# A change to a kernel

A Trainium2 kernel in raw Bass. Each change is traced through the code before it is run; then its result is given, and at the end why.

## The inputs

The reference program's inputs, by name, type and shape:

~~~text
x: float32 [2, 256, 256]
ctx_768: float32 [2, 4096, 192]
mask_BxS_bf1: bool [2, 256]
mask_BxS2_bf1: bool [2, 4096]
L0_xattn_Wq: float32 [256, 256]
L0_xattn_bq: float32 [256]
L0_xattn_Wk: float32 [192, 256]
L0_xattn_bk: float32 [256]
L0_xattn_Wv: float32 [192, 256]
L0_xattn_bv: float32 [256]
L0_xattn_Wo: float32 [256, 256]
L0_xattn_bo: float32 [256]
L0_attn_Uq: float32 [8, 32, 32]
L0_attn_Vq: float32 [8, 32, 32]
L0_attn_bq: float32 [8, 32]
L0_attn_Uk: float32 [8, 32, 32]
L0_attn_Vk: float32 [8, 32, 32]
L0_attn_bk: float32 [8, 32]
L0_attn_Uv: float32 [8, 32, 32]
L0_attn_Vv: float32 [8, 32, 32]
L0_attn_bv: float32 [8, 32]
L0_ffn_gate_w: float32 [16, 256]
L0_ffn_w1: float32 [16, 256, 128]
L0_ffn_w3: float32 [16, 256, 128]
L0_ffn_w2: float32 [16, 128, 256]
L1_xattn_Wq: float32 [256, 128]
L1_xattn_Wk: float32 [192, 128]
L1_xattn_Wv: float32 [192, 256]
L1_xattn_W_film_in: float32 [256, 512]
L1_xattn_b_film_in: float32 [512]
L1_xattn_W_film_out: float32 [256, 512]
L1_xattn_b_film_out: float32 [512]
L1_xattn_g_norm_in: float32 [256]
L1_xattn_b_norm_in: float32 [256]
L1_xattn_g_norm_out: float32 [256]
L1_xattn_b_norm_out: float32 [256]
L1_xattn_g_ffn: float32 [256]
L1_xattn_b_ffn: float32 [256]
L1_xattn_W1: float32 [256, 1024]
L1_xattn_b1: float32 [1024]
L1_xattn_W2: float32 [1024, 256]
L1_xattn_b2: float32 [256]
L1_xattn_log_dt: float32 [256]
L1_xattn_A_re: float32 [256, 64]
L1_xattn_A_im: float32 [256, 64]
L1_xattn_C_re: float32 [256, 64]
L1_xattn_C_im: float32 [256, 64]
L1_xattn_D_skip: float32 [256]
L1_xattn_mod_gate: float32 []
L1_attn_W_Q: float32 [8, 256, 32]
L1_attn_W_K: float32 [8, 256, 32]
L1_attn_W_V: float32 [8, 256, 32]
L1_attn_W_G: float32 [256, 256]
L1_attn_W_O: float32 [256, 256]
L1_attn_gn_weight: float32 [256]
L1_attn_gn_bias: float32 [256]
L1_ffn_W: float32 [32, 256, 256]
L1_ffn_b: float32 [32, 256]
L1_ffn_ids: int32 [8]
L1_ffn_weights: float32 [8]
~~~

## The kernel

This version passes the check below. Parts that the changes do not touch are left out, as marked.

~~~python
import math
import numpy as np
import concourse.bass as bass
from concourse import mybir
F32 = mybir.dt.float32
BF16 = mybir.dt.bfloat16
F32R = mybir.dt.float32r
I32 = mybir.dt.int32
U8 = mybir.dt.uint8
BYTES = {F32: 4, F32R: 4, BF16: 2, I32: 4, U8: 1}
ALU = mybir.AluOpType
ACT = mybir.ActivationFunctionType
AX = mybir.AxisListType
P = 128
D = 256
DC = 192
DCM = DC - P
NB = 2
S = 256
T = NB * S
NT = T // P
# ... lines 22 to 32 left out
NROW = NSTK * D0 + 1
EPS = 1e-5
class Flag:
    def __init__(self, sem, base):
        self.sem, self.base, self.n = sem, base, 0
    def up(self, ins, by=1):
        self.n += by
        return ins.then_inc(self.sem, by)
    def at(self, n):
        return self.sem, self.base + n
class Steps:
    def __init__(self, eng, own):
        self.eng, self.own, self.last = eng, own, None
    def do(self, ins, flag=None):
        flag = flag or self.own
        flag.up(ins)
        self.last = flag
    def wait(self):
        if self.last:
            self.eng.wait_ge(*self.last.at(self.last.n))
    def then(self, ins, flag=None):
        self.do(ins, flag)
        self.wait()
def constants():
    w = 2 * np.pi * (np.arange(S)[None, :] + 0.5) * np.arange(S)[:, None] / (2 * S)
    dft = np.stack([np.cos(w), np.sin(w), np.cos(w).T / S, np.sin(w).T / S]).astype(np.float32)
# ... lines 59 to 61 left out
    scale = base ** (pos / base_len)
# ... lines 63 to 65 left out
    tabs = []
# ... lines 67 to 71 left out
def build(nc, ins, out):
    pe, act, dve, pool, sp = nc.tensor, nc.scalar, nc.vector, nc.gpsimd, nc.sync
    END = nc.sbuf_usable_end // 32 * 32
    marks, flags, idle = [], [], []
    spot = [-(-nc.sbuf_base // 32) * 32]
    def sb(name, shape, dt=F32):
        size = -(-math.prod(shape[1:]) * BYTES[dt] // 32) * 32
        spot[0] += size
        assert spot[0] <= END, (name, spot[0] - END)
        return nc.alloc_sbuf_tensor_at(name, shape, dt, offset=spot[0] - size)
    def phase_begins(at=None):
        marks.append(spot[0])
        spot[0] = spot[0] if at is None else at
        flags.append([])
    def phase_ends():
        nc.all_engine_barrier()
        spot[0] = marks.pop()
        idle.extend((f.sem, f.base + f.n) for f in flags.pop())
    def flag(name):
        f = Flag(*idle.pop(0)) if idle else Flag(nc.alloc_semaphore(name), 0)
        flags[-1].append(f)
        return f
    def run(*programs):
        with nc.allow_non_contiguous_dma(reason="short vectors and small transposed weights"):
            for program in programs:
                program()
    def row(name):
        return ins[name].rearrange("(a n) -> a n", a=1)
    def halves(name):
        return ins[name].rearrange("(k p) n -> p k n", p=P)
    phase_begins()
    bank = nc.alloc_psum_tensor("bank", [P, 8, 512], F32)
    ident = sb("ident", [P, P])
    identb = sb("identb", [P, P], BF16)
    ones = sb("ones", [P, 512])
# ... lines 107 to 109 left out
    xT = sb("xT", [P, 2, T])
# ... lines 111 to 115 left out
    ln_var, ln_root, ln_made = flag("ln_var"), flag("ln_root"), flag("ln_made")
    turned, xT_made = flag("turned"), flag("xT_made")
    proj_made, x_added = flag("proj_made"), flag("x_added")
    vec = Steps(dve, flag("vec"))
# ... lines 120 to 129 left out
        ident_made.up(pool.affine_select(out=ident[:, :], in_=ident[:, :], compare_op=ALU.not_equal, fill=1.0,
                                         base=0, pattern=[[-1, P]], channel_multiplier=1))
    run(start_sync, start_pool, start_vector)
    def norm_stats(src):
        for i in range(NT):
            vec.do(dve.bn_stats(stats[:, i, :], src[:, i, :]))
        vec.wait()
        for i in range(NT):
            vec.do(dve.bn_aggr(mv[:, i, :], stats[:, i, :]))
        vec.wait()
# ... lines 140 to 152 left out
    def turn_tensor(src, banks=(0, 1)):
        for kt in range(2):
# ... lines 155 to 157 left out
    def turn_scalar(k, banks=(0, 1)):
        for kt in range(2):
            act.wait_ge(*turned.at(2 * k + kt + 1))
# ... lines 161 to 179 left out
    spot[0] = END - 8 * 32 * (LA + LB) * 4
    Ap = [sb(f"Ap{c}", [P, 4, LA, 32]) for c in "ri"]
    Bp = [sb(f"Bp{c}", [P, 4, LB, 32]) for c in "ri"]
    spot[0] = below
# ... lines 184 to 190 left out
    s4_in, wch_made, s4_turned, s4T_made, rabs_made = (flag(n) for n in (
        "s4_in", "wch_made", "s4_turned", "s4T_made", "rabs_made"))
# ... lines 193 to 214 left out
        for dst, src in zip(wch, (are, aim)):
# ... lines 216 to 226 left out
        for k, src in enumerate(s4_src):
# ... lines 228 to 234 left out
        for k, dst in enumerate(s4_dst):
# ... lines 236 to 283 left out
        for name, at, n in WEIGHTS:
# ... lines 285 to 317 left out
            s4_in.up(act.dma_start(tile[:, :, :], ins["L1_xattn_" + n].rearrange("(t p) n -> p t n", p=P)), 16)
# ... lines 319 to 418 left out
    def keys_tensor():
# ... lines 420 to 428 left out
        def turn_tokens(kt):
            if kt == 0:
                pe.wait_ge(*ln_made.at(4))
# ... lines 432 to 478 left out
    NP_, HALF_P = NH // 2, P // 2
# ... lines 480 to 611 left out
    def heads_tensor():
        def max_step(p, u):
# ... lines 614 to 622 left out
            for a in range(2):
                rows = slice(HALF_P * a, HALF_P * a + NROW)
# ... lines 625 to 643 left out
        def scores(p, j):
            at = UNITS * p + 2 * j
            if j == 0:
                pe.wait_ge(*max_read.at(place[p, "rows"] + 1))
            if at >= 2:
                pe.wait_ge(*p_made.at(at - 1))
            for c in range(2):
                k0 = (2 * j + c) * P
                for a in range(2):
                    rows = slice(HALF_P * a, HALF_P * a + NROW)
# ... lines 654 to 679 left out
        for at in range(place[1, LEAD - 1] + 1):
# ... lines 681 to 771 left out
    HA, DA = 8, 32
# ... lines 773 to 802 left out
    def low_tensor():
# ... lines 804 to 812 left out
        pe.wait_ge(*ln_made.at(4 * 2))
# ... lines 814 to 867 left out
    def low_scalar():
# ... lines 869 to 872 left out
        for k in range(2):
            act.wait_ge(*low_up.at(2 + k + 1))
            if k == 0:
                act.wait_ge(*lowb_in.at(48))
                act.wait_ge(*lowq_scaled.at(1))
                qk_made[1].up(act.activation(qk["q"][:, 1, :], bank[:, 6, :], ACT.Identity, bias=lowb[:, 0, 1:2],
                                          scale=float(DA) ** -0.5))
            else:
                qk_made[1].up(act.activation(qk["k"][:, 1, :], bank[:, 7, :], ACT.Identity, bias=lowb[:, 1, 1:2]))
        for i in range(NT):
            act.wait_ge(*mA_made.at(i + 1))
            for m in range(2):
                if i:
                    act.wait_ge(*sA_turned.at(2 * i + m - 1))
                for h in range(4):
                    sA_made.up(act.activation(sA[:, 4 * m + h, :], bank[:, h, m * S:(m + 1) * S], ACT.Exp,
                                              bias=mA[:, 4 * m + h:4 * m + h + 1]))
    def low_vector():
# ... lines 891 to 895 left out
        vec.wait()
# ... lines 897 to 899 left out
        for k, c in enumerate("qk"):
# ... lines 901 to 924 left out
        def divide(u):
# ... lines 926 to 929 left out
            vec.then(dve.tensor_tensor(oA[:, :, :], o[:, :, 0:DA],
                                       rA[:, :].rearrange("p (h a) -> p h a", a=1).to_broadcast([P, 4, DA]), ALU.mult), oA_read)
# ... lines 932 to 941 left out
    run(low_pool, low_sync, low_vector, low_scalar, low_tensor)
    phase_ends()
    NE, FI, TOP, PAD = 16, 128, 4, 4
    phase_begins()
# ... lines 946 to 955 left out
    gate = [sb(f"gate{j}", [P, T]) for j in range(2)]
    hid = [sb(f"hid{j}", [P, T]) for j in range(2)]
    w_in = [flag(f"w_in{i}") for i in range(4)]
    gate_in, gw_turned, gwT_made, lg_made, nm_made, prob_made, gu_made, gate_done, hid_done, y_made, y_added = (
        flag(n) for n in ("gate_in", "gw_turned", "gwT_made", "lg_made", "nm_made", "prob_made", "gu_made", "gate_done",
                          "hid_done", "y_made", "y_added"))
    def moe_sync():
        gate_in.up(sp.dma_start(gwr[:, :], ins["L0_ffn_gate_w"]), 16)
        for e in range(NE):
            if e >= 4:
                sp.wait_ge(*y_made.at(e - 3))
            for k, w in enumerate((ins["L0_ffn_w1"], ins["L0_ffn_w3"])):
                w_in[e % 4].up(sp.dma_start(w13[e % 4][:, k, :, :], w[e].rearrange("(k p) i -> p k i", p=P)), 16)
            w_in[e % 4].up(sp.dma_start(w2e[e % 4][:, :], ins["L0_ffn_w2"][e]), 16)
    def moe_tensor():
        pe.wait_ge(*ln_made.at(4 * 3))
        turn_tensor(tokens_of(xn))
        pe.wait_ge(*gate_in.at(16))
        for kt in range(2):
            t = pe.transpose(bank[:, 2, kt * NE:(kt + 1) * NE], gwr[:, kt * P:(kt + 1) * P], ident[0:NE, 0:NE])
# ... lines 976 to 978 left out
        for i in range(NT):
            for kt in range(2):
                t = pe.matmul(bank[:, 3, i * NE:(i + 1) * NE], xT[:, kt, i * P:(i + 1) * P], gwT[:, kt, :],
                              start=(kt == 0), stop=(kt == 1))
        lg_made.up(t)
        def up(e):
            j = e % 2
            pe.wait_ge(*w_in[e % 4].at(48 * (e // 4 + 1)))
            if e >= 2:
                pe.wait_ge(*hid_done.at(e - 1))
            for k in range(2):
                for kt in range(2):
                    t = pe.matmul(bank[:, 2 * j + k, :], w13[e % 4][:, k, kt, :], xT[:, kt, :], start=(kt == 0), stop=(kt == 1))
            gu_made.up(t)
# ... lines 993 to 1007 left out
    def moe_scalar():
# ... lines 1009 to 1011 left out
        for i in range(NT):
            prob_made.up(act.activation(prob[:, i, 0:NE], lg[:, i, :], ACT.Exp, bias=nm[:, i:i + 1], accum_out=den[:, i:i + 1]))
# ... lines 1014 to 1018 left out
    def moe_vector():
# ... lines 1020 to 1026 left out
        for k in range(PAD):
            vec.do(dve.memset(prob[:, :, NE + k:NE + k + 1], -1.0 - k))
        vec.then(dve.reciprocal(den[:, :], den[:, :]))
        for i in range(NT):
            vec.do(dve.tensor_scalar(prob[:, i, 0:NE], prob[:, i, 0:NE], den[:, i:i + 1], None, ALU.mult))
        vec.wait()
        for i in range(NT):
            vec.do(dve.max(best[:, i, :], prob[:, i, :]))
        vec.wait()
        for k in range(PAD):
            vec.do(dve.memset(best[:, :, TOP + k:TOP + k + 1], -1.0 - k))
        vec.wait()
        for i in range(NT):
            vec.do(dve.match_replace(rest[:, i, :], best[:, i, :], prob[:, i, :], 0.0))
        vec.then(dve.tensor_reduce(den[:, :], best[:, :, 0:TOP], AX.X, ALU.add))
        vec.do(dve.reciprocal(den[:, :], den[:, :]))
        vec.then(dve.tensor_tensor(weight[:, :, :], prob[:, :, 0:NE], rest[:, :, 0:NE], ALU.subtract))
        for i in range(NT):
            vec.do(dve.tensor_scalar(weight[:, i, :], weight[:, i, :], den[:, i:i + 1], None, ALU.mult))
        vec.wait()
# ... lines 1047 to 1066 left out
    run(moe_sync, moe_vector, moe_scalar, moe_tensor)
    phase_ends()
    H1, D1, KTOP = 4, 32, 32
    phase_begins()
    xt = sb("xt", [P, NT, D])
    xh = sb("xh", [P, NT, D])
    c0T = [sb("c0T1", [P, T]), sb("c0T2", [DCM, T])]
    Kf = sb("Kf", [P, 2, 2, D])
    phase_begins()
    tabs = sb("tabs", [P, 4, 2, S])
    KT = sb("KT", [P, 2, D])
    wq1 = sb("wq1", [P, 2, P])
    m8 = sb("m8", [NB, S2], U8)
# ... lines 1080 to 1085 stand in the diff
    wq1_in, mask_in, tabs_in, q1_made, q1_split, q1_stored, mrow_made = (flag(n) for n in (
        "wq1_in", "mask_in", "tabs_in", "q1_made", "q1_split", "q1_stored", "mrow_made"))
    K_made, kst_act, kst_dve, K_stored, KT_in, Kf_made, Kf_copied = (flag(n) for n in (
        "K_made", "kst_act", "kst_dve", "K_stored", "KT_in", "Kf_made", "Kf_copied"))
# ... lines 1090 to 1095 stand in the diff
        for b in range(NB):
            q1_stored.up(sp.dma_start(q1_parts_d[b * P:(b + 1) * P, :, :], q1p[:, :, b * S:(b + 1) * S]), 16)
        sp.wait_ge(*mrow_made.at(1))
        q1_stored.up(sp.dma_start(mask_d, mrow[:, :]), 16)
        sp.wait_ge(*kst_act.at(4))
        sp.wait_ge(*kst_dve.at(4))
        for q in range(4):
            for t in range(2):
                at = t * P + q * 32
                K_stored.up(sp.dma_start(K_d.rearrange("(a b) d -> b a d", b=LB)[:, :, at:at + 32],
# ... lines 1106 to 1112 stand in the diff
        pe.wait_ge(*wq1_in.at(16))
        pe.wait_ge(*xT_made.at(10))
        for kt in range(2):
            t = pe.matmul(bank[:, 2, :], wq1[:, kt, :], xT[:, kt, :], start=(kt == 0), stop=(kt == 1))
        q1_made.up(t)
        pe.wait_ge(*powers_made.at(1))
        for t_ in range(2):
            hs = slice(t_ * NSTATE, (t_ + 1) * NSTATE)
            for g in range(32):
                at = (t_ * 32 + g) * LA
                for c in range(2):
                    for q in range(4):
# ... lines 1125 to 1130 stand in the diff
        pe.wait_ge(*kst_dve.at(4))
        for c in range(2):
            for ft in range(2):
                for lt in range(2):
                    t = pe.matmul(bank[:, 4 + c, ft * D:(ft + 1) * D], tabs[:, c, lt, ft * P:(ft + 1) * P], KT[:, lt, :],
                                  start=(lt == 0), stop=(lt == 1))
            Kf_made.up(t)
    kp = bank[:, 4:8, :].rearrange("p c n -> p (c n)").rearrange("p (t g a) -> p t g a", t=2, g=32)
    def prep_scalar():
        norm_scalar(3)
        turn_scalar(4)
        norm_scalar(4)
        act.wait_ge(*K_made.at(1))
# ... lines 1144 to 1149 stand in the diff
    def prep_vector():
        norm_vector(xt, x)
        vec.wait()
        norm_vector(xh, xt)
        dve.wait_ge(*q1_made.at(1))
        vec.then(dve.tensor_scalar(q1f[:, :], bank[:, 2, :], 1.0 / math.sqrt(D1), None, ALU.mult))
        split3_vector(lambda k: q1p[:, k, :], q1f[:, :], q1r[:, :], q1_split)
        dve.wait_ge(*mask_in.at(16))
        mrow_made.up(dve.tensor_scalar(mrow[:, :], m8[:, :], 1e18, -1e18, ALU.mult, ALU.add))
        dve.wait_ge(*K_made.at(1))
# ... lines 1160 to 1167 stand in the diff
    NG = S2 // GC
    HALF = S2 // 2
    NQ = 8
# ... lines 1171 to 1180 stand in the diff
    spare = sb("spare", [P, S2])
    below = sb("below", [P, S2], BF16)
    minus = sb("minus", [P, P], BF16)
    cand = sb("cand", [P, NG, 8])
    cleft = sb("cleft", [P, NG * 8])
# ... lines 1186 to 1192 left out
    cn = [sb(f"cn{j}", [P, 4, DC]) for j in range(2)]
    aT = [xT[:, j, :].rearrange("p (c q) -> p c q", c=4) for j in range(2)]
    c0 = xn[:, :, 0:DC]
    tm8 = sb("tm8", [P, NT], U8)
    tmask = sb("tmask", [P, NT])
    ctxn_d = ins["ctx_768"].rearrange("b (c p) d -> b p c d", p=P)
# ... lines 1199 to 1202 left out
    s_made, s_taken, sel, over_made, over_summed, over_in, exact, picked = (flag(n) for n in (
        "s_made", "s_taken", "sel", "over_made", "over_summed", "over_in", "exact", "picked"))
# ... lines 1205 to 1213 left out
    LATE = NTL - 2
    def turns(s):
        return int(2 <= s < NTL + 2), int(s + 1 < NTL)
# ... lines 1217 to 1220 left out
    def nth_cut(t, k):
        return pieces_before(t + 2) + sum(turns(t + 2)) * k
# ... lines 1223 to 1225 left out
    def best_sync():
        def load_keys(b, h):
            if b:
                sp.wait_ge(*s_made.at(nth_cut(H1 + h, 3) + 1))
            kd = k1_parts_d[b * P + h * D1:b * P + (h + 1) * D1, :, :]
            for s, part in enumerate((0, 1, 2, 0)):
# ... lines 1232 to 1234 left out
        mask1_in.up(sp.dma_start(mq[0:2 * NB, :], mask_d.rearrange("b (a n) -> (b a) n", a=2)), 16)
        qd = q1_parts_d.rearrange("(m d) s q -> d m s q", d=D1)
        for s, part in enumerate((0, 0, 0, 2)):
# ... lines 1238 to 1242 left out
        tm_in.up(sp.dma_start(tm8[:, :], ins["mask_BxS_bf1"].rearrange("b (t p) -> p (b t)", p=P)), 16)
        next_keys = {2: 0, 4: 1, 7: 2, 10: 3}
        for at in range(NQ * NGRP):
            if at in next_keys:
                load_keys(1, next_keys[at])
# ... lines 1248 to 1253 stand in the diff
            q = slice(qt * P, (qt + 1) * P)
            b0 = 2 * (nth % 3)
            if nth >= 3:
                pe.wait_ge(*s_taken.at(nth - 2))
            keys = [slice((2 * k + c) * 512, (2 * k + c + 1) * 512) for c in range(2)]
# ... lines 1259 to 1266 left out
            s_made.up(m)
# ... lines 1268 to 1272 left out
        def cut_score(t, k):
            pe.wait_ge(*below_made.at(4 * t + k + 1))
            piece(t, k, nth_cut(t, k), True)
        def sum_over(t):
# ... lines 1277 to 1280 left out
            over_summed.up(pe.matmul(bank[0:1, 6, 0:1], over[:, :], ones[:, 0:1], start=True, stop=True))
        def turn_quad(grp, n):
# ... lines 1283 to 1289 left out
            pe.wait_ge(*over_in.at(min(NTL, 4 * grp + 6 + (n >= 2) + (n >= 5))))
            for c in range(4):
                k0 = (4 * n + c) * P
                m = pe.transpose(bank[:, 6, c * P:(c + 1) * P], total[grp % 3][:, k0:k0 + P], ident[:, :])
            total_turned.up(m)
        def weigh_quad(grp, n):
# ... lines 1296 to 1300 left out
            for c in range(4):
                m = pe.matmul(bank[:, 7, grp % 2 * 256:grp % 2 * 256 + DC], aT[at % 2][:, c, :], cn[at % 2][:, c, :],
                              start=(n == 0 and c == 0), stop=(n == NQ - 1 and c == 3))
            c0_made.up(m)
        pe.wait_ge(*consts_made.at(2 * NB + 1))
# ... lines 1306 to 1309 left out
        for s in range(NTL + 2):
            for k in range(4):
                if s >= 2:
                    cut_score(s - 2, k)
                if s + 1 < NTL:
                    score(s + 1, k)
                if k == 0 and 1 <= s <= NTL:
# ... lines 1317 to 1328 left out
        for k, (lo, n) in enumerate(((0, P), (P, DCM))):
            for i in range(NT):
                if k == 0:
                    pe.wait_ge(*c0_masked.at(i + 1))
                m = pe.transpose(bank[0:n, 4 + k, i * P:(i + 1) * P], c0[:, i, lo:lo + n], ident[:, :])
            c0_turned.up(m)
    def best_scalar():
        def copy_scores(t, k):
            nth = nth_piece(t, k)
            b0 = 2 * (nth % 3)
            act.wait_ge(*s_made.at(nth + 1))
# ... lines 1340 to 1343 left out
            s_taken.up(act.copy(home(t)[:, k * 1024:(k + 1) * 1024], bank[:, b0:b0 + 2, :].rearrange("p c n -> p (c n)")))
        def sum_best(t):
            j = t % 2
            act.wait_ge(*picked.at(t + 1))
            e_summed.up(act.activation(etop[:, :], top[j][:, :], ACT.Exp, bias=ntop[:, j:j + 1], accum_out=ssum[:, j:j + 1]))
        def log_sum(t):
            j = t % 2
            act.wait_ge(*e_summed.at(t + 1))
            lsum_made.up(act.activation(lsum[:, j:j + 1], ssum[:, j:j + 1], ACT.Ln, scale=float(H1)))
        def exp_bias(t):
            j = t % 2
            act.wait_ge(*lsum_made.at(t + 1))
            ebias_made.up(act.activation(ebias[:, j:j + 1], lsum[:, j:j + 1], ACT.Identity, bias=ntop[:, j:j + 1], scale=-1.0))
        def mark_below(t, k):
            if t:
                act.wait_ge(*s_made.at(nth_cut(t - 1, k) + 1))
            part = slice(k * 1024, (k + 1) * 1024)
            below_made.up(act.activation(below[:, part], home(t)[:, part], ACT.Relu, bias=steep_thr[:, t % 2:t % 2 + 1],
                                         scale=-STEEP))
        def exps(t, k):
            nth = nth_cut(t, k)
# ... lines 1365 to 1367 left out
            act.wait_ge(*s_made.at(nth + 1))
            s_taken.up(act.activation(home(t)[:, k * 1024:(k + 1) * 1024], bank[:, b0:b0 + 2, :].rearrange("p c n -> p (c n)"),
                                      ACT.Exp, bias=ebias[:, t % 2:t % 2 + 1]))
        def copy_quad(grp, n):
# ... lines 1372 to 1375 left out
            aT_made.up(act.copy(xT[:, at % 2, :], bank[:, 6, :]))
# ... lines 1377 to 1379 left out
        for s in range(NTL + 2):
            for k in range(4):
                if s >= 2:
                    exps(s - 2, k)
                if s + 1 < NTL:
                    copy_scores(s + 1, k)
                if 1 <= s <= NTL:
# ... lines 1387 to 1397 left out
        for k, n in enumerate((P, DCM)):
            act.wait_ge(*c0_turned.at(k + 1))
            c0T_made.up(act.copy(c0T[k][:, :], bank[0:n, 4 + k, :]))
    def best_vector():
# ... lines 1402 to 1406 left out
        def take8(dst, src, left, done):
            dve.wait_ge(*done.at(done.n))
            done.up(dve.max(dst, src))
            dve.wait_ge(*done.at(done.n))
            done.up(dve.match_replace(left, dst, src, LOW))
# ... lines 1412 to 1445 left out
        def add_late(t, k):
            part = slice(k * 1024, (k + 1) * 1024)
            dve.wait_ge(*s_taken.at(nth_cut(t, k) + 1))
# ... lines 1449 to 1453 left out
        def copy_c0(grp):
# ... lines 1455 to 1457 left out
            c0_copied.up(dve.tensor_copy(c0[:, grp, :], bank[:, 7, grp % 2 * 256:grp % 2 * 256 + DC]))
            dve.wait_ge(*c0_copied.at(grp + 1))
            c0_masked.up(dve.tensor_scalar(c0[:, grp, :], c0[:, grp, :], tmask[:, grp:grp + 1], None, ALU.mult))
        for r in range(2 * NB):
            consts_made.up(dve.tensor_copy(pick[r][:, :], identb[:, r:r + 1].to_broadcast([P, P])))
# ... lines 1463 to 1465 left out
        for s in range(NTL + 2):
            for k in range(4):
                if s < NTL:
                    candidates(s, k)
                if k == 0 and 1 <= s <= NTL:
                    over_to_sbuf(s - 1)
                if k == (s < NTL) and 1 <= s <= NTL:
                    settle(s - 1)
                if s >= NTL:
                    add_late(s - 2, k)
            if s < NTL:
# ... lines 1477 to 1480 left out
    def best_pool():
# ... lines 1482 to 1484 left out
        for t in range(LATE):
# ... lines 1486 to 1488 left out
            for k in range(4):
                part = slice(k * 1024, (k + 1) * 1024)
                pool.wait_ge(*s_taken.at(nth_cut(t, k) + 1))
                if added.n >= 4:
                    pool.wait_ge(*added.at(added.n - 3))
# ... lines 1494 to 1648 stand in the diff
    NQD = 2 * NB
    KA = 8
    phase_begins()
    wr_ = {c: sb(f"wr_{c}", [P, 2, D]) for c in "QKVGO"}
    wsw = {c: sb(f"wsw_{c}", [P, 2, D]) for c in "QK"}
    rtab = sb("rtab", [P, 4, 2, S])
    rmask = sb("rmask", [P, 3, P])
    gnv = sb("gnv", [P, 2, D])
    qkr = {c: sb(f"qkr_{c}", [P, 2, T]) for c in "QK"}
    rtmp = sb("rtmp", [P, T])
# ... lines 1659 to 1681 left out
    def ret_sync():
        for c in "QKV":
            for k in range(2):
                ret_in.up(sp.dma_start(wr_[c][:, k, :].rearrange("p (h e) -> p h e", h=HR),
                                       ins["L1_attn_W_" + c][:, k * P:(k + 1) * P, :].rearrange("h p e -> p h e")), 16)
        for c in "GO":
            ret_in.up(sp.dma_start(wr_[c][:, :, :], halves("L1_attn_W_" + c)), 16)
        for k in range(4):
            ret_in.up(sp.dma_start(rtab[:, k, :, :], ins["rotary"][k].rearrange("(t p) n -> p t n", p=P)), 16)
        for k, n in enumerate(("weight", "bias")):
            ret_in.up(sp.dma_start(gnv[:, k, :], row("L1_attn_gn_" + n).to_broadcast([P, D])), 16)
        ids_in.up(sp.dma_start(ids[:, :], row("L1_ffn_ids")), 16)
        ids_in.up(sp.dma_start(wts[:, :], row("L1_ffn_weights").to_broadcast([P, KA])), 16)
        sp.wait_ge(*ids_in.at(32))
        for k in range(KA):
            a = sp.value_load(ids[0:1, k:k + 1], min_val=0, max_val=31)
            wsel_in.up(sp.dma_start(wsel[:, k, :, :], ins["L1_ffn_W"][bass.ds(a, 1), :, :]
                                    .rearrange("a (t p) d -> p (a t) d", p=P)), 16)
            wsel_in.up(sp.dma_start(bsel[:, k, :], ins["L1_ffn_b"][bass.ds(a, 1), :]), 16)
# ... lines 1701 to 1703 left out
    def ret_pool():
# ... lines 1705 to 1711 left out
        for k, dst in enumerate((gnw, gnb)):
            gn_made.up(pool.tensor_tensor(dst[:, :, :], gr[:, :, :], gnv[:, k:k + 1, :].to_broadcast([P, NT, D]), ALU.mult))
    def ret_tensor():
        pe.wait_ge(*ln_made.at(4 * 8))
# ... lines 1716 to 1719 left out
        for n, c in enumerate("QK"):
            for m in range(2):
                if n:
                    pe.wait_ge(*rot_done.at(m + 1))
                for k, w in enumerate((wr_[c], wsw[c])):
                    for kt in range(2):
                        t = pe.matmul(bank[:, 2 * m + k, :], w[:, kt, m * P:(m + 1) * P], xT[:, kt, :],
                                      start=(kt == 0), stop=(kt == 1))
                rot_made.up(t)
        for i in range(NT):
            for k, c in enumerate("VG"):
                for kt in range(2):
                    t = pe.matmul(bank[:, 4 + i, k * D:(k + 1) * D], xT[:, kt, i * P:(i + 1) * P], wr_[c][:, kt, :],
                                  start=(kt == 0), stop=(kt == 1))
            vg_made.up(t)
        def scores(n):
# ... lines 1736 to 1738 left out
            for lo, w, at in ((0, 2 * P, 0), (P, P, 2 * P)):
                for h in range(4):
                    r = slice(h * DR, (h + 1) * DR)
                    t = pe.matmul(bank[:, h, at:at + w], qkr["K"][r, m, b * S + lo:b * S + lo + P],
                                  qkr["Q"][r, m, b * S + lo:b * S + lo + w], start=True, stop=True)
            r_scored.up(t)
        def weigh(n):
            b, m = n // 2, n % 2
            pe.wait_ge(*r_masked.at(n + 1))
            for h in range(4):
                cols = slice((4 * m + h) * DR, (4 * m + h + 1) * DR)
                s = sR[n % 2]
                vv = [vr[:, b * 2 + kt, cols] for kt in range(2)]
# ... lines 1752 to 1764 left out
        for kt in range(2):
            for ot in range(2):
                t = pe.transpose(bank[:, 2 + kt, ot * P:(ot + 1) * P], wmix[:, ot, kt * P:(kt + 1) * P], ident[:, :])
            mix_turned.up(t)
        pe.wait_ge(*yr_made.at(NB))
        turn_tensor(lambda i, kt: flat(yr, i)[:, kt * P:(kt + 1) * P])
        pe.wait_ge(*xT_made.at(16))
        project_tensor(xT, wr_["O"], None, 4)
        pe.wait_ge(*ln_made.at(4 * 9))
# ... lines 1774 to 1776 left out
        project_tensor(xT, wmT, bmix[0:1, :], 4)
    def ret_scalar():
        norm_scalar(7)
        turn_scalar(6)
        for i in range(NT):
            act.wait_ge(*vg_made.at(i + 1))
            vg_copied.up(act.copy(vr[:, i, :], bank[:, 4 + i, 0:D]))
            vg_copied.up(act.activation(gr[:, i, :], bank[:, 4 + i, D:2 * D], ACT.Silu))
        act.preload_act_table_set("sqrt_and_others")
        for b in range(NB):
            act.wait_ge(*r_weighed.at(2 * (b + 1)))
            yr_copied.up(act.copy(yr[:, 2 * b:2 * b + 2, :, :].rearrange("p t h d -> p t (h d)"), bank[:, 4 + 2 * b:6 + 2 * b, 0:D]))
            act.wait_ge(*gv_made.at(b + 1))
            gv_root.up(act.sqrt(gv[:, 2 * b:2 * b + 2, :], gv[:, 2 * b:2 * b + 2, :]))
        for kt in range(2):
            act.wait_ge(*mix_turned.at(kt + 1))
            wmT_made.up(act.copy(wmT[:, kt, :], bank[:, 2 + kt, 0:D]))
# ... lines 1794 to 1796 left out
    def ret_vector():
# ... lines 1798 to 1816 left out
        for n, c in enumerate("QK"):
            for m in range(2):
                dve.wait_ge(*rot_made.at(2 * n + m + 1))
                ctab, stab = (rtab[:, 2 * n + k, m:m + 1, :].to_broadcast([P, NB, S]) for k in range(2))
                turned_q, raw_c, raw_s, part = (a.rearrange("p (b s) -> p b s", b=NB) for a in (
# ... lines 1822 to 1827 left out
        for n in range(NQD):
# ... lines 1829 to 1831 left out
            r_masked.up(dve.tensor_tensor(sR[n % 2][:, :, :, :].rearrange("p h c q -> p h (c q)"), bank[:, 0:4, 0:3 * P],
                                          rmask[:, :, :].rearrange("p (a c) q -> p a (c q)", a=1).to_broadcast([P, 4, 3 * P]),
# ... lines 1834 to 1856 left out
        vec.wait()
# ... lines 1858 to 1881 left out
~~~

## The check

Each version is built for the chip and then run in the instruction-level simulator with its race detector on. The run must end, and the outputs must be finite and agree with the reference within bounds. A version can fail by a data race, a semaphore race, a deadlock, NaN or inf, wrong values, a read of memory that it has not written, or a refusal by the build. The simulator fills memory that was never written with NaN and refuses most reads of bytes that still belong to an earlier tile.

## Change 1, to the kernel above

~~~diff
--- before.py
+++ after.py
@@ -1080,6 +1080,14 @@
     mrow = sb("mrow", [NB, S2], BF16)
     q1f, q1r, q1p = sb("q1f", [P, T]), sb("q1r", [P, T]), sb("q1p", [P, 3, T], BF16)
     kst = sb("kst", [P, LA, 2, 32])
+    wv1, wv2 = sb("wv1", [P, D]), sb("wv2", [DCM, D])
+    film = sb("film", [P, 2, 2, 2 * D])
+    wvT = sb("wvT", [P, 2, DC])
+    wvf1, wvf2 = sb("wvf1", [P, 2, 2 * D]), sb("wvf2", [DCM, 2, 2 * D])
+    norm_in = sb("norm_in", [P, 2, D])
+    wvf_d = nc.dram_tensor("wvf_d", [DC, 2, 2 * D], F32).ap()
+    film_in, wv_turned, wvT_made, wvf_made, wvf_copied, wvf_stored, norm_in_in = (flag(n) for n in (
+        "film_in", "wv_turned", "wvT_made", "wvf_made", "wvf_copied", "wvf_stored", "norm_in_in"))
     mask_d = nc.dram_tensor("mask_d", [NB, S2], BF16).ap()
     q1_parts_d = nc.dram_tensor("q1_parts_d", [NB * P, 3, S], BF16).ap()
     K_d = nc.dram_tensor("K_d", [S, D], F32).ap()
@@ -1090,6 +1098,12 @@
     def prep_sync():
         wq1_in.up(sp.dma_start(wq1[:, :, :], halves("L1_xattn_Wq")), 16)
         mask_in.up(sp.dma_start(m8[:, :], ins["mask_BxS2_bf1"]), 16)
+        film_in.up(sp.dma_start(wv1[:, :], ins["L1_xattn_Wv"][0:P, :]), 16)
+        film_in.up(sp.dma_start(wv2[:, :], ins["L1_xattn_Wv"][P:DC, :]), 16)
+        for k, n in enumerate(("in", "out")):
+            film_in.up(sp.dma_start(film[:, k, :, :], halves("L1_xattn_W_film_" + n)), 16)
+        for k, n in enumerate(("g_norm_in", "b_norm_in")):
+            norm_in_in.up(sp.dma_start(norm_in[:, k, :], row("L1_xattn_" + n).to_broadcast([P, D])), 16)
         for k in range(2):
             tabs_in.up(sp.dma_start(tabs[:, k, :, :], ins["dft"][k].rearrange("(t p) n -> p t n", p=P)), 16)
         sp.wait_ge(*q1_split.at(1))
@@ -1106,7 +1120,11 @@
                                          kst[32 * q:32 * q + LB, :, t, :]), 16)
         sp.wait_ge(*K_stored.at(16 * 8))
         KT_in.up(sp.dma_start(KT[:, :, :], K_d.rearrange("(t p) d -> p t d", p=P)), 16)
+        sp.wait_ge(*wvf_copied.at(4))
+        wvf_stored.up(sp.dma_start(wvf_d[0:P], wvf1[:, :, :]), 16)
+        wvf_stored.up(sp.dma_start(wvf_d[P:DC], wvf2[:, :, :]), 16)
         sp.wait_ge(*q1_stored.at(48))
+        sp.wait_ge(*wvf_stored.at(32))
     def prep_tensor():
         pe.wait_ge(*ln_made.at(4 * 4))
         turn_tensor(tokens_of(xt))
@@ -1125,6 +1143,20 @@
                         t = pe.matmul(bank[32 * q:32 * q + LB, 4 + at // 512, at % 512:at % 512 + LA],
                                       Bp[c][hs, q, :, g], Ap[c][hs, q, :, g], start=(c == 0), stop=(c == 1))
         K_made.up(t)
+        pe.wait_ge(*film_in.at(64))
+        for kt in range(2):
+            pe.transpose(bank[:, 3, kt * DC:kt * DC + P], wv1[:, kt * P:(kt + 1) * P], ident[:, :])
+            t = pe.transpose(bank[:, 3, kt * DC + P:(kt + 1) * DC], wv2[:, kt * P:(kt + 1) * P], ident[0:DCM, 0:DCM])
+        wv_turned.up(t)
+        pe.wait_ge(*wvT_made.at(1))
+        for rows, at, n in ((slice(0, P), 0, 0), (slice(P, DC), P, 1)):
+            for k in range(2):
+                if n:
+                    pe.wait_ge(*wvf_copied.at(k + 1))
+                for kt in range(2):
+                    t = pe.matmul(bank[0:rows.stop - rows.start, k, :], wvT[:, kt, rows], film[:, k, kt, :],
+                                  start=(kt == 0), stop=(kt == 1))
+                wvf_made.up(t)
         pe.wait_ge(*KT_in.at(16))
         pe.wait_ge(*tabs_in.at(32))
         pe.wait_ge(*kst_act.at(4))
@@ -1144,6 +1176,12 @@
         for q in range(4):
             rows = slice(32 * q, 32 * q + LB)
             kst_act.up(act.copy(kst[rows, :, 0, :].rearrange("p a g -> p g a"), kp[rows, 0, :, :]))
+        act.wait_ge(*wv_turned.at(1))
+        wvT_made.up(act.copy(wvT[:, :, :].rearrange("p k c -> p (k c)"), bank[:, 3, 0:2 * DC]))
+        for n, (dst, rows) in enumerate(((wvf1, P), (wvf2, DCM))):
+            for k in range(2):
+                act.wait_ge(*wvf_made.at(2 * n + k + 1))
+                wvf_copied.up(act.copy(dst[:, k, :], bank[0:rows, k, :]))
         for c in range(2):
             act.wait_ge(*Kf_made.at(c + 1))
             Kf_copied.up(act.copy(Kf[:, c, :, :].rearrange("p f d -> p (f d)"), bank[:, 4 + c, :]))
@@ -1160,8 +1198,13 @@
         for q in range(4):
             rows = slice(32 * q, 32 * q + LB)
             kst_dve.up(dve.tensor_copy(kst[rows, :, 1, :].rearrange("p a g -> p g a"), kp[rows, 1, :, :]))
+        dve.wait_ge(*norm_in_in.at(32))
+        for i in range(NT):
+            vec.then(dve.tensor_tensor(xh[:, i, :], xh[:, i, :], norm_in[:, 0, :], ALU.mult))
+            vec.then(dve.tensor_tensor(xh[:, i, :], xh[:, i, :], norm_in[:, 1, :], ALU.add))
     run(prep_sync, prep_vector, prep_scalar, prep_tensor)
     phase_ends()
+    film_in, tabs_in, vecs_in, ff_in, ff2_in = (flag(n) for n in ("film_in", "tabs_in", "vecs_in", "ff_in", "ff2_in"))
     phase_begins()
     NTL, NGRP = NB * 2 * H1, NB * 2
     GC = 128
@@ -1171,10 +1214,26 @@
     NEX = 10
     LOW = -3e38
     STEEP = 2.0 ** 66
+    HID = 4 * D
+    MT = HID // P
+    NAMES = ("g_norm_out", "b_norm_out", "D_skip", "b2")
+    beneath = spot[0]
+    tabs = sb("film_tabs", [P, 4, 2, S])
+    wvf1, wvf2 = sb("wvf1_", [P, 2, 2 * D]), sb("wvf2_", [DCM, 2, 2 * D])
+    gb = sb("gb", [P, 2, 2 * D])
+    vecs = sb("vecs", [P, len(NAMES), D])
+    mgate = sb("mgate", [P, 1])
+    W1 = sb("W1", [P, 2, HID])
+    W2 = sb("W2", [P, MT, D])
+    b1 = sb("b1", [P, MT])
+    gcol = sb("gcol", [P, 2, 2])
+    ahead_top = spot[0]
+    spot[0] = beneath
     K1s = sb("K1s", [P, H1, S2], BF16)
     qA = sb("qA", [P, NB * H1, S], BF16)
     mq = sb("mq", [P, S2 // 2], BF16)
     qB = sb("qB", [P, NB * H1, S], BF16)
+    assert ahead_top <= spot[0], (ahead_top, spot[0])
     pick = [sb(f"pick{r}", [P, P], BF16) for r in range(2 * NB)]
     total = [sb(f"total{i}", [P, S2]) for i in range(3)]
     work = [sb(f"work{i}", [P, S2]) for i in range(3)]
@@ -1248,6 +1307,21 @@
             if at >= 2:
                 sp.wait_ge(*c0_made.at(at - 1))
             cn_in[at % 2].up(sp.dma_start(cn[at % 2][:, :, :], ctxn_d[at // (2 * NQ)][:, at % NQ * 4:at % NQ * 4 + 4, :]), 16)
+        sp.wait_ge(*s_made.at(nth_cut(NTL - 1, 3) + 1))
+        film_in.up(sp.dma_start(wvf1[:, :, :], wvf_d[0:P]), 16)
+        film_in.up(sp.dma_start(wvf2[:, :, :], wvf_d[P:DC]), 16)
+        film_in.up(sp.dma_start(mgate[:, :], ins["L1_xattn_mod_gate"].rearrange("(a n) -> a n", a=1).to_broadcast([P, 1])), 16)
+        for k, n in enumerate(("in", "out")):
+            film_in.up(sp.dma_start(gb[:, k, :], row("L1_xattn_b_film_" + n).to_broadcast([P, 2 * D])), 16)
+        for k in range(4):
+            tabs_in.up(sp.dma_start(tabs[:, k, :, :], ins["dft"][k].rearrange("(t p) n -> p t n", p=P)), 16)
+        for k, n in enumerate(NAMES):
+            vecs_in.up(sp.dma_start(vecs[:, k, :], row("L1_xattn_" + n).to_broadcast([P, D])), 16)
+        ff_in.up(sp.dma_start(W1[:, :, :], halves("L1_xattn_W1")), 16)
+        for k, n in enumerate(("g_ffn", "b_ffn")):
+            ff_in.up(sp.dma_start(gcol[:, k, :], ins["L1_xattn_" + n].rearrange("(k p) -> p k", p=P)), 16)
+        ff_in.up(sp.dma_start(b1[:, :], ins["L1_xattn_b1"].rearrange("(k p) -> p k", p=P)), 16)
+        ff2_in.up(sp.dma_start(W2[:, :, :], halves("L1_xattn_W2")), 16)
     def best_tensor():
         def piece(t, k, nth, cut):
             b, qt, h = t // 8, t // H1 % 2, t % H1
@@ -1494,155 +1568,140 @@
                 added.up(pool.tensor_tensor(acc[:, part], acc[:, part], home(t)[:, part], ALU.add))
     run(best_sync, best_pool, best_vector, best_scalar, best_tensor)
     phase_ends()
-    HID = 4 * D
-    MT = HID // P
-    NAMES = ("g_norm_in", "b_norm_in", "g_norm_out", "b_norm_out", "g_ffn", "b_ffn", "D_skip")
-    phase_begins()
-    tabs = sb("film_tabs", [P, 4, 2, S])
-    wv1, wv2 = sb("wv1", [P, D]), sb("wv2", [DCM, D])
-    film = sb("film", [P, 2, 2, 2 * D])
-    bfilm = sb("bfilm", [1, 2, 2 * D])
-    vecs = sb("vecs", [P, 7, D])
-    mgate = sb("mgate", [P, 1])
-    W1 = sb("W1", [P, 2, HID])
-    W2 = sb("W2", [P, MT, D])
-    b1 = sb("b1", [P, MT])
-    b2 = sb("b2", [1, D])
-    ctT = sb("ctT", [P, 2, T])
+    phase_begins(ahead_top)
     mod = sb("mod", [P, 2, NT, 2 * D])
-    Xf = sb("Xf", [P, 2, 2, NB, D])
     Yf = sb("Yf", [P, 2, 2, NB, D])
-    tmpf = sb("tmpf", [P, NB, D])
+    tmpf = sb("tmpf", [P, 2, NB, D])
+    xd = sb("xd", [P, NT, D])
     xt2 = sb("xt2", [P, NT, D])
     ffh = sb("ffh", [P, MT, T])
+    W1g = sb("W1g", [P, 2, HID])
+    b1g = sb("b1g", [P, MT])
     VEC = {n: vecs[:, k, :] for k, n in enumerate(NAMES)}
-    film_tabs_in = flag("film_tabs_in")
-    film_in, vecs_in, ff_in, ct_made, ctT_made, mod_made, mod_copied, xh_made = (flag(n) for n in (
-        "film_in", "vecs_in", "ff_in", "ct_made", "ctT_made", "mod_made", "mod_copied", "xh_made"))
-    Xf_made, Xf_copied, Yf_made, y_back, hf_made, ff_up, ffh_made, ff_down = (flag(n) for n in (
-        "Xf_made", "Xf_copied", "Yf_made", "y_back", "hf_made", "ff_up", "ffh_made", "ff_down"))
-    def film_sync():
-        film_in.up(sp.dma_start(wv1[:, :], ins["L1_xattn_Wv"][0:P, :]), 16)
-        film_in.up(sp.dma_start(wv2[:, :], ins["L1_xattn_Wv"][P:DC, :]), 16)
-        film_in.up(sp.dma_start(mgate[:, :], ins["L1_xattn_mod_gate"].rearrange("(a n) -> a n", a=1).to_broadcast([P, 1])), 16)
-        for k, n in enumerate(("in", "out")):
-            film_in.up(sp.dma_start(film[:, k, :, :], halves("L1_xattn_W_film_" + n)), 16)
-            film_in.up(sp.dma_start(bfilm[:, k, :], row("L1_xattn_b_film_" + n)), 16)
-        for k in range(4):
-            film_tabs_in.up(sp.dma_start(tabs[:, k, :, :], ins["dft"][k].rearrange("(t p) n -> p t n", p=P)), 16)
-        for k, n in enumerate(NAMES):
-            vecs_in.up(sp.dma_start(vecs[:, k, :], row("L1_xattn_" + n).to_broadcast([P, D])), 16)
-        ff_in.up(sp.dma_start(W1[:, :, :], halves("L1_xattn_W1")), 16)
-        ff_in.up(sp.dma_start(W2[:, :, :], halves("L1_xattn_W2")), 16)
-        ff_in.up(sp.dma_start(b2[:, :], row("L1_xattn_b2")), 16)
-        ff_in.up(sp.dma_start(b1[:, :], ins["L1_xattn_b1"].rearrange("(k p) -> p k", p=P)), 16)
+    gb_made, mod_made, mod_taken, xh_made, b1_made, b1_done, W1g_made = (flag(n) for n in (
+        "gb_made", "mod_made", "mod_taken", "xh_made", "b1_made", "b1_done", "W1g_made"))
+    Xf_made, Xf_read, Yf_made, y_back, ff_up, ffh_made, ff_down = (flag(n) for n in (
+        "Xf_made", "Xf_read", "Yf_made", "y_back", "ff_up", "ffh_made", "ff_down"))
     def film_tensor():
-        pe.wait_ge(*film_in.at(16 * 7))
-        for m in range(2):
-            pe.matmul(bank[:, m, :], wv1[:, m * P:(m + 1) * P], c0T[0][:, :], start=True, stop=False)
-            ct_made.up(pe.matmul(bank[:, m, :], wv2[:, m * P:(m + 1) * P], c0T[1][:, :], start=False, stop=True))
-        pe.wait_ge(*ctT_made.at(2))
-        for k in range(2):
-            if k:
-                pe.wait_ge(*mod_copied.at(NT))
+        def modulations(k):
             for i in range(NT):
-                for kt in range(2):
-                    pe.matmul(bank[:, 4 + i, :], ctT[:, kt, i * P:(i + 1) * P], film[:, k, kt, :], start=(kt == 0), stop=False)
-                mod_made.up(pe.matmul(bank[:, 4 + i, :], ones[0:1, 0:P], bfilm[0:1, k, :], start=False, stop=True))
+                if k:
+                    pe.wait_ge(*mod_taken.at(i + 1))
+                pe.matmul(bank[:, 4 + i, :], c0T[0][:, i * P:(i + 1) * P], wvf1[:, k, :], start=True, stop=False)
+                mod_made.up(pe.matmul(bank[:, 4 + i, :], c0T[1][:, i * P:(i + 1) * P], wvf2[:, k, :], start=False, stop=True))
+        pe.wait_ge(*film_in.at(16 * 5))
+        modulations(0)
+        pe.wait_ge(*ff_in.at(16 * 4))
+        for m in range(MT):
+            for kt in range(2):
+                t = pe.matmul(bank[:, 3, m:m + 1], W1[:, kt, m * P:(m + 1) * P], gcol[:, 1, kt:kt + 1], start=(kt == 0), stop=(kt == 1))
+        b1_made.up(t)
         xhv = xh[:, :, :].rearrange("p (b t) d -> p t b d", b=NB)
-        pe.wait_ge(*xh_made.at(1))
-        pe.wait_ge(*film_tabs_in.at(64))
-        for c in range(2):
-            for ft in range(2):
+        pe.wait_ge(*tabs_in.at(64))
+        pe.wait_ge(*b1_done.at(1))
+        pe.wait_ge(*xh_made.at(NT))
+        for ft in range(2):
+            for c in range(2):
                 for lt in range(2):
-                    t = pe.matmul(bank[:, c * 2 + ft, :], tabs[:, c, lt, ft * P:(ft + 1) * P], xhv[:, lt, :, :],
+                    t = pe.matmul(bank[:, 2 * ft + c, :], tabs[:, c, lt, ft * P:(ft + 1) * P], xhv[:, lt, :, :],
                                   start=(lt == 0), stop=(lt == 1))
-                Xf_made.up(t)
-        pe.wait_ge(*Yf_made.at(4))
-        for nt in range(2):
-            for k, (c, ft) in enumerate(((0, 0), (0, 1), (1, 0), (1, 1))):
-                t = pe.matmul(bank[:, nt, :], tabs[:, 2 + c, ft, nt * P:(nt + 1) * P],
-                              Yf[:, c, ft, :, :].rearrange("p b d -> p (b d)"), start=(k == 0), stop=(k == 3))
+            Xf_made.up(t)
+        modulations(1)
+        for ft in range(2):
+            pe.wait_ge(*Yf_made.at(2 * (ft + 1)))
+            for nt in range(2):
+                for c in range(2):
+                    t = pe.matmul(bank[:, nt, :], tabs[:, 2 + c, ft, nt * P:(nt + 1) * P],
+                                  Yf[:, c, ft, :, :].rearrange("p b d -> p (b d)"), start=(ft == 0 and c == 0), stop=(ft == 1 and c == 1))
         y_back.up(t)
-        pe.wait_ge(*hf_made.at(NT))
+        pe.wait_ge(*ln_made.at(4 * 6))
         turn_tensor(tokens_of(xh), banks=(2, 3))
-        pe.wait_ge(*ff_in.at(64))
+        pe.wait_ge(*W1g_made.at(2))
+        pe.wait_ge(*ff2_in.at(16))
         pe.wait_ge(*xT_made.at(12))
-        for m in range(MT):
+        def up(m):
             if m >= 2:
                 pe.wait_ge(*ffh_made.at(m - 1))
             for kt in range(2):
-                t = pe.matmul(bank[:, 2 + m % 2, :], W1[:, kt, m * P:(m + 1) * P], xT[:, kt, :], start=(kt == 0), stop=(kt == 1))
+                t = pe.matmul(bank[:, 2 + m % 2, :], W1g[:, kt, m * P:(m + 1) * P], xT[:, kt, :], start=(kt == 0), stop=(kt == 1))
             ff_up.up(t)
-        pe.wait_ge(*ffh_made.at(MT))
-        pe.wait_ge(*mod_copied.at(2 * NT))
-        for i in range(NT):
-            for m in range(MT):
-                pe.matmul(bank[:, 4 + i, 0:D], ffh[:, m, i * P:(i + 1) * P], W2[:, m, :], start=(m == 0), stop=False)
-            ff_down.up(pe.matmul(bank[:, 4 + i, 0:D], ones[0:1, 0:P], b2[0:1, :], start=False, stop=True))
+        up(0)
+        for m in range(MT):
+            if m + 1 < MT:
+                up(m + 1)
+            pe.wait_ge(*ffh_made.at(m + 1))
+            for i in range(NT):
+                t = pe.matmul(bank[:, 4 + i, 0:D], ffh[:, m, i * P:(i + 1) * P], W2[:, m, :], start=(m == 0), stop=(m == MT - 1))
+                if m == MT - 1:
+                    ff_down.up(t)
     def film_scalar():
-        for m in range(2):
-            act.wait_ge(*ct_made.at(m + 1))
-            ctT_made.up(act.copy(ctT[:, m, :], bank[:, m, :]))
-        act.wait_ge(*film_in.at(16 * 7))
-        for k in range(2):
-            for i in range(NT):
-                act.wait_ge(*mod_made.at(NT * k + i + 1))
-                mod_copied.up(act.activation(mod[:, k, i, :], bank[:, 4 + i, :], ACT.Copy, scale=mgate[:, 0:1]))
-        for c in range(2):
-            for ft in range(2):
-                act.wait_ge(*Xf_made.at(2 * c + ft + 1))
-                Xf_copied.up(act.copy(Xf[:, c, ft, :, :].rearrange("p b d -> p (b d)"), bank[:, c * 2 + ft, :]))
         norm_scalar(5)
         turn_scalar(5, banks=(2, 3))
-        act.wait_ge(*ff_in.at(64))
+        act.wait_ge(*b1_done.at(1))
         for m in range(MT):
             act.wait_ge(*ff_up.at(m + 1))
-            ffh_made.up(act.activation(ffh[:, m, :], bank[:, 2 + m % 2, :], ACT.Gelu, bias=b1[:, m:m + 1]))
+            ffh_made.up(act.activation(ffh[:, m, :], bank[:, 2 + m % 2, :], ACT.Gelu, bias=b1g[:, m:m + 1]))
         norm_scalar(6)
     def film_vector():
-        def affine(dst, src, g, b, i):
-            vec.then(dve.tensor_tensor(dst[:, i, :], src[:, i, :], VEC[g], ALU.mult))
-            vec.then(dve.tensor_tensor(dst[:, i, :], dst[:, i, :], VEC[b], ALU.add))
-        def modulate(dst, k, i):
-            vec.then(dve.scalar_tensor_tensor(dst[:, i, :], mod[:, k, i, 0:D], 1.0, dst[:, i, :], ALU.add, ALU.mult))
-            vec.then(dve.tensor_tensor(dst[:, i, :], dst[:, i, :], mod[:, k, i, D:2 * D], ALU.add))
-        dve.wait_ge(*vecs_in.at(16 * 7))
-        dve.wait_ge(*mod_copied.at(2 * NT))
-        for i in range(NT):
-            affine(xh, xh, "g_norm_in", "b_norm_in", i)
-            modulate(xh, 0, i)
-        xh_made.up(dve.tensor_copy(tmpf[:, 0, 0:1], xh[:, 0, 0:1]))
-        dve.wait_ge(*Xf_copied.at(4))
+        def take(k, i):
+            dve.wait_ge(*mod_made.at(NT * k + i + 1))
+            vec.then(dve.scalar_tensor_tensor(mod[:, k, i, :], bank[:, 4 + i, :], mgate[:, 0:1], gb[:, k, :], ALU.mult, ALU.add),
+                     mod_taken)
+        dve.wait_ge(*film_in.at(16 * 5))
+        for k in range(2):
+            vec.do(dve.tensor_scalar(gb[:, k, :], gb[:, k, :], mgate[:, 0:1], None, ALU.mult))
+        vec.wait()
+        vec.then(dve.tensor_scalar(gb[:, :, 0:D], gb[:, :, 0:D], 1.0, None, ALU.add))
+        for i in range(NT):
+            take(0, i)
+            vec.then(dve.tensor_tensor(xh[:, i, :], mod[:, 0, i, 0:D], xh[:, i, :], ALU.mult))
+            vec.then(dve.tensor_tensor(xh[:, i, :], xh[:, i, :], mod[:, 0, i, D:2 * D], ALU.add), xh_made)
+        dve.wait_ge(*b1_made.at(1))
+        b1_done.up(dve.tensor_tensor(b1g[:, :], bank[:, 3, 0:MT], b1[:, :], ALU.add))
+        for kt in range(2):
+            W1g_made.up(dve.tensor_scalar(W1g[:, kt, :], W1[:, kt, :], gcol[:, 0, kt:kt + 1], None, ALU.mult))
+        dve.wait_ge(*vecs_in.at(16 * len(NAMES)))
         for ft in range(2):
             kb = [Kf[:, c, ft:ft + 1, :].to_broadcast([P, NB, D]) for c in range(2)]
-            Xc, Xs = (Xf[:, c, ft, :, :] for c in range(2))
-            for c, (a0, a1, op) in enumerate(((kb[0], kb[1], ALU.subtract), (kb[1], kb[0], ALU.add))):
-                vec.then(dve.tensor_tensor(Yf[:, c, ft, :, :], Xc, a0, ALU.mult))
-                vec.then(dve.tensor_tensor(tmpf[:, :, :], Xs, a1, ALU.mult))
-                vec.then(dve.tensor_tensor(Yf[:, c, ft, :, :], Yf[:, c, ft, :, :], tmpf[:, :, :], op), Yf_made)
+            Xc, Xs = (bank[:, 2 * ft + c, :].rearrange("p (b d) -> p b d", b=NB) for c in range(2))
+            dve.wait_ge(*Xf_made.at(ft + 1))
+            if ft:
+                vec.wait()
+            vec.do(dve.tensor_tensor(Yf[:, 0, ft, :, :], Xc, kb[0], ALU.mult))
+            vec.do(dve.tensor_tensor(tmpf[:, 0, :, :], Xs, kb[1], ALU.mult))
+            vec.do(dve.tensor_tensor(Yf[:, 1, ft, :, :], Xc, kb[1], ALU.mult))
+            Xf_read.up(dve.tensor_tensor(tmpf[:, 1, :, :], Xs, kb[0], ALU.mult))
+            vec.wait()
+            dve.wait_ge(*Xf_read.at(ft + 1))
+            vec.do(dve.tensor_tensor(Yf[:, 0, ft, :, :], Yf[:, 0, ft, :, :], tmpf[:, 0, :, :], ALU.subtract), Yf_made)
+            vec.do(dve.tensor_tensor(Yf[:, 1, ft, :, :], Yf[:, 1, ft, :, :], tmpf[:, 1, :, :], ALU.add), Yf_made)
+        for i in range(NT):
+            take(1, i)
+            vec.do(dve.tensor_tensor(xd[:, i, :], xh[:, i, :], VEC["D_skip"], ALU.mult))
+            vec.do(dve.tensor_tensor(xt[:, i, :], xt[:, i, :], mod[:, 1, i, D:2 * D], ALU.add))
+        vec.wait()
         dve.wait_ge(*y_back.at(1))
         for i in range(NT):
             b, nt = i // 2, i % 2
-            vec.then(dve.tensor_tensor(xh[:, i, :], xh[:, i, :], VEC["D_skip"], ALU.mult))
-            vec.then(dve.tensor_tensor(xh[:, i, :], bank[:, nt, b * D:(b + 1) * D], xh[:, i, :], ALU.add))
-            modulate(xh, 1, i)
-            vec.then(dve.tensor_tensor(xt2[:, i, :], xh[:, i, :], xt[:, i, :], ALU.add))
+            vec.then(dve.tensor_tensor(xd[:, i, :], bank[:, nt, b * D:(b + 1) * D], xd[:, i, :], ALU.add))
+            vec.then(dve.tensor_tensor(xd[:, i, :], xd[:, i, :], mod[:, 1, i, 0:D], ALU.mult))
+            vec.then(dve.tensor_tensor(xt2[:, i, :], xd[:, i, :], xt[:, i, :], ALU.add))
         norm_vector(xh, xt2)
+        for i in range(NT):
+            vec.do(dve.tensor_tensor(xt2[:, i, :], xt2[:, i, :], VEC["b2"], ALU.add))
+            vec.do(dve.tensor_tensor(x[:, i, :], x[:, i, :], VEC["b_norm_out"], ALU.add))
         vec.wait()
         for i in range(NT):
-            vec.then(dve.tensor_tensor(xh[:, i, :], xh[:, i, :], VEC["g_ffn"], ALU.mult))
-            vec.then(dve.tensor_tensor(xh[:, i, :], xh[:, i, :], VEC["b_ffn"], ALU.add), hf_made)
-        for i in range(NT):
             dve.wait_ge(*ff_down.at(i + 1))
-            vec.then(dve.tensor_tensor(xt2[:, i, :], bank[:, 4 + i, 0:D], xt2[:, i, :], ALU.add))
+            vec.do(dve.tensor_tensor(xt2[:, i, :], bank[:, 4 + i, 0:D], xt2[:, i, :], ALU.add))
+        vec.wait()
         dve.wait_ge(*xT_made.at(12))
         norm_vector(xh, xt2)
         vec.wait()
         for i in range(NT):
-            affine(xh, xh, "g_norm_out", "b_norm_out", i)
+            vec.then(dve.tensor_tensor(xh[:, i, :], xh[:, i, :], VEC["g_norm_out"], ALU.mult))
             vec.then(dve.tensor_tensor(x[:, i, :], x[:, i, :], xh[:, i, :], ALU.add))
-    run(film_sync, film_vector, film_scalar, film_tensor)
+    run(film_vector, film_scalar, film_tensor)
     phase_ends()
     phase_ends()
     HR, DR = 8, 32
~~~

### Trace

1. The hunks in order.
- Prep allocations: `wv1`, `wv2`, `film`, `wvT`, `wvf1`, `wvf2`, `norm_in`, DRAM `wvf_d`, and seven flags.
- `prep_sync`: four loads on `film_in`, two on `norm_in_in`, two stores on `wvf_stored`.
- `prep_tensor`: transposes into bank 3, products into banks 0 and 1.
- `prep_scalar`: one copy out of bank 3, four out of banks 0 and 1. `prep_vector`: scales `xh` in place.
- After the prep phase: five flags in the outer phase.
- Best phase: film buffers laid under `K1s`, `qA`, `mq`, `qB`, and loads at the end of `best_sync`.
- Film phase: starts at `ahead_top`, has no sync program, folds gains and biases, and reorders PE and DVE work.

2. Prep counts. `film_in` receives 2 + 2 DMAs = 64, and PE waits `film_in.at(64)`. `norm_in_in` receives 32 and DVE waits 32. `wvf_stored` receives 32 and SP waits 32. Growth is about 22 KB in a phase far smaller than the best phase. `Ap` and `Bp` lie at the top of SBUF, and the printed prep buffers add up to under 60 KB.

3. Prep PSUM. Bank 3 takes columns kt*192 to kt*192+192, 384 in all. Each transpose has matching shapes: `wv2` is [64, 128] in, [128, 64] out, with `ident[0:DCM, 0:DCM]`. Are banks 0 and 1 free for the products? `turn_tensor` filled them, and PE passed `pe.wait_ge(*xT_made.at(10))`, so ACT has read them. Trips: n=0, k=0 gives `wvf_made` 1; n=0, k=1 gives 2; n=1, k=0 waits `wvf_copied` 1 and reuses bank 0; n=1, k=1 waits 2 and reuses bank 1. ACT takes them in the same order. The K product stays in banks 4 to 7. No collision or cycle appears.

4. Arithmetic of the fold. The old code formed (c0·Wv)·film. The new `wvT` has D on partitions and is `lhsT` against `film[:, k, kt, :]`, which gives Wv·film with DC rows. Rows 0..127 go to `wvf1` and 128..191 to `wvf2`, as `c0T` is split. The same numbers result up to rounding.

5. SP order: `KT_in` is issued before `sp.wait_ge(*wvf_copied.at(4))`. PE needs `KT_in` only after the new products, and ACT reaches them after `kst_act`, so no loop closes. SP waits for both stores before the barrier, so the later read of `wvf_d` on SP is ordered, as the Trainium skill's DMA page requires (a dependent DMA must wait for the earlier one's semaphore).

6. Does DVE read `xh` in prep before the normalisation lands? `norm_vector(xh, xt)` is followed by `vec.then(... q1f ...)`, which waits on a later DVE instruction. The normalising instructions stand earlier in the same queue, and the VectorE queue is strict FIFO. The Trainium skill's VectorE page warns of stale reads only between neighbours with no semaphore or intervening operation; here both exist. Whether the last normalising instruction counts on `ln_made` is in left-out lines, but the wait on the later `q1f` instruction covers it in any case. K_made likewise covers many earlier instructions by its last increment.

7. The overlay. With S2 = 4096, film bytes per partition are: tabs 8192, wvf1 4096, wvf2 4096, gb 4096, vecs 4096, mgate 32, W1 8192, W2 8192, b1 32, gcol 32, total 41056. K1s 32768 + qA 4096 + mq 4096 + qB 4096 = 45056. The assertion holds. These four buffers feed score matmuls.

8. Are those matmuls finished before the overwriting loads? `sp.wait_ge(*s_made.at(nth_cut(NTL - 1, 3) + 1))`: at s = NTL+1, `turns` gives (1, 0), so the piece number is `pieces_before(NTL+1) + 3`, the last piece, and +1 is the total. Each piece ends with `s_made.up(m)`. PE increments in program order, so every read is over. Writes into the region by the earlier loads were waited for by PE before use, hence ordered too. SP reaches this wait after the `cn` loop, whose waits do not depend on it.

9. Loads in flight over the barrier write only below `ahead_top`. Film scratch starts at `ahead_top`, so it does not touch them. Their flags belong to the outer phase and are not handed out at the best phase's end. Counts: film_in 5, tabs_in 4, vecs_in 4, ff_in 4, ff2_in 1, each matched by a wait: `16 * 5`, 64, `16 * len(NAMES)`, `16 * 4`, 16. Film space is 41056 + 61472 bytes, less than the old film phase took.

10. Film start. PE fills banks 4..7, `mod_made` 1..4. DVE forms gate·bias, adds 1 to the first half after `vec.wait()`, then `take(0, i)` gives gate·m + gb: one PSUM input, legal. PE then writes eight single columns to bank 3; each group is complete before the next `start`, which clears bits and not data. DVE adds `b1` after `b1_made`; PE passed `ff_in` before that, so `b1`, `gcol` and `W1` are present. PE waits `b1_done` before bank 3 is reused, and `xh_made.at(NT)` before it reads `xh`.

11. Forward transform: ft=0 fills banks 0 and 1, ft=1 fills 2 and 3. DVE reads with one PSUM operand each. For ft=1, `if ft: vec.wait()` waits `Yf_made` 2 before `tmpf` is rewritten. `vec.wait()` plus `Xf_read` covers all four products. PE meanwhile runs `modulations(1)`: the wait for `mod_taken` i+1 frees bank 4+i. DVE takes these after Yf, with no cycle.

12. Inverse: `Yf_made.at(2)` implies banks 0 and 1 were read. Banks 0 and 1 accumulate over ft in turn, each with one `start`. `Yf_made` 4 precedes the transposes into banks 2 and 3. `ln_made` 24 follows every `take(1, i)`, so banks 4..7 are free for the down products.

13. Feed-forward: `up(0)`, `up(1)`, then down(0); `up(2)` waits `ffh_made` 1, already passed; the last trip m=7 does not call `up(8)`. Four open groups lie in four different banks. `ff_down` reaches 4. ACT reads `b1g` after `b1_done`.

14. Algebra: (y + xh·D)·m + shift + xt equals the old value; `b2` enters `xt2` after the norm has its input; `b_norm_out` enters `x` early; the g/b fold into W1 and b1 is exact.

15. Does `xt2 += b2` overtake the norm's reads of `xt2`? It follows them on the same in-order engine: a write after a read. The Trainium skill warns of stale read-after-write, not of this order, and the skill says a next operation starts after the pipe empties unless not held, so a slight doubt stays. The write of slice 0 comes after four normalising instructions, and each slice's write lags its read by at least four instructions if the norm ends in a per-tile loop, whose lines are left out.

16. Weighing: every new counter and bank reuse closes. The riskiest new access is the load over `K1s` while scores run, closed by the wait on the last `s_made`. The remaining doubt is the unwaited write to `xt2` after the norm. The forecast is a pass.

Verdict before the run: it passes the check (chance of passing: 82 in 100).

### Result

The version passed the check. It also gave the right result on a Trainium2 chip.

## Why change 1 passed

A near version failed with a data race:

~~~text
RaceCondition: Single-core race (core 0)
WRITE(mod_14461) without proper synchronization with prior op WRITE(film_tabs_10479) that updates kparts_out1 to 432, but this WRITE only waited on kparts_out1 >= 416. The prior op is SDMA packets on HWDGE queue of SP (qSPDynamicHW) engines 0,1,2,3,4,5,6,7,8,9,10,11,12,13,14,15 (#660 on engine 0).
Prior Instruction I-10638 :  SP DMACopy out=[dt.float32@film_tabs_10479_set:[[2048, 128], [256, 2], [1, 256]]] in=[dt.float32@in_dft_set:[[256, 128], [32768, 2], [1, 256]]] queue=qSPDynamicHW mode=Copy oob_is_err=True cce_op=AluOpType.bypass single_packet=False ant_dge_precooked=True  update:S[kparts_out1]+=16
[cut]
~~~

From that version to this one:

~~~diff
--- before.py
+++ after.py
@@ -1569,5 +1569,5 @@
     run(best_sync, best_pool, best_vector, best_scalar, best_tensor)
     phase_ends()
-    phase_begins()
+    phase_begins(ahead_top)
     mod = sb("mod", [P, 2, NT, 2 * D])
     Yf = sb("Yf", [P, 2, 2, NB, D])
@@ -1615,5 +1615,5 @@
                                   Yf[:, c, ft, :, :].rearrange("p b d -> p (b d)"), start=(ft == 0 and c == 0), stop=(ft == 1 and c == 1))
         y_back.up(t)
-        pe.wait_ge(*ln_made.at(4 * 7))
+        pe.wait_ge(*ln_made.at(4 * 6))
         turn_tensor(tokens_of(xh), banks=(2, 3))
         pe.wait_ge(*W1g_made.at(2))
~~~

The loads at the end of `best_sync` may still be in flight when the film phase begins. SP waits for none of them, and `nc.all_engine_barrier()` does not wait for these DMAs' completion semaphores. Two facts keep this safe. The flags belong to the outer phase, so they are not recycled. `phase_begins(ahead_top)` puts the film scratch above every buffer being loaded.

The near version had `phase_begins()`, which left `spot[0]` at the base where `film_tabs` also begins, so `mod` lay on top of it. Its message names `WRITE(mod_14461)` against `WRITE(film_tabs_10479)`, with 416 waited and 432 needed. The printed pattern has no offset, so this is likely the first of the four table loads. DVE writes `mod` after `film_in.at(16 * 5)` and `mod_made`, and neither covers `tabs_in`. The rule comes from the Trainium skill, and the message fits it: a DMA's full completion count shows that its data has landed, and a lower count does not.

The near version's other line, `ln_made.at(4 * 7)`, asks for 28. The first `norm_vector(xh, xt2)` brings the count to 24, and norm 6 needs `ff_down`, which PE issues after that wait. That would be a deadlock; the run stopped at the race, so it is not run. `at(4 * 6)` avoids it. The load over `K1s` is held by the wait on the last `s_made`.

The trace in hindsight. The forecast was right. Step 9 decided it: loads in flight write only below `ahead_top`, scratch starts there, and the flags stay in the outer phase. The recount agrees: 41056 bytes ahead, 61472 of scratch, and 45056 for the four score buffers. Step 16 ranked the load over `K1s` as riskiest, while the near failure was the scratch of step 9. Step 12 used `ln_made` 24 without checking that 28 could not be reached. Steps 6 and 15 rested partly on the left-out norm lines. The pass and the correct chip result show no fault from the unwaited write to `xt2`, although one chip result does not prove an order.

To carry over. When SP starts loads in one phase for the next, as here, check that the next phase's scratch starts above all their destinations and that their semaphores outlive the phase, since the barrier does not cover them. Check too that each shared norm count waited on is reachable before the waiter's own later work.
